# Last-block PSUM bank reassignment and an earlier output projection for the next-to-last block

A Trainium2 kernel in raw Bass, reviewed for correctness before it was run.

## The reference

~~~python
import numpy as np
import jax
import jax.numpy as jnp
def _softmax(x, axis=-1):
    return jax.nn.softmax(x, axis=axis)
def _gelu(x):
    return jax.nn.gelu(x, approximate=True)
def _silu(x):
    return jax.nn.silu(x)
def _sigmoid(x):
    return jax.nn.sigmoid(x)
def _layernorm(x, axis=-1, eps=1e-05):
    m = jnp.mean(x, axis=axis, keepdims=True)
    v = jnp.var(x, axis=axis, keepdims=True)
    return (x - m) / jnp.sqrt(v + eps)
def _scatter_add(tgt, idx, src, axis=0):
    return tgt.at[idx].add(src)
def _segment_sum(src, seg, n):
    return jax.ops.segment_sum(src, seg, n)
kernel_name = 'mk_recurrent_d1_jaxref_r8_a6aeac'
def setup_inputs(seed: int=0):
    np.random.seed(seed)
    _w = jnp.asarray
    def _L0_attn_setup():
        import math
        import jax, jax.numpy as jnp
        import numpy as np
        HIDDEN = 128
        NUM_LAYERS = 24
        LAYER_ID = 4
        def _time_params():
            h = HIDDEN
            ratio_0_to_1 = LAYER_ID / (NUM_LAYERS - 1)
            ratio_1_to_almost_0 = 1.0 - LAYER_ID / NUM_LAYERS
            zigzag = 0.5 * (jnp.arange(1, h + 1) % 3 - 1)
            time_first = jnp.full(h, math.log(0.3)) + zigzag
            idx = jnp.arange(0, h)
            time_decay = -5 + 8 * (idx / (h - 1)) ** (0.7 + 1.3 * ratio_0_to_1)
            x = jnp.arange(h) / h
            time_mix_key = jnp.power(x, ratio_1_to_almost_0)
            time_mix_value = time_mix_key + 0.3 * ratio_0_to_1
            time_mix_receptance = jnp.power(x, 0.5 * ratio_1_to_almost_0)
            return (time_decay.astype(jnp.float32), time_first.astype(jnp.float32), time_mix_key.astype(jnp.float32), time_mix_value.astype(jnp.float32), time_mix_receptance.astype(jnp.float32))
        def _wkv(time_decay, time_first, k, v):
            B, T, H = k.shape
            td = -jnp.exp(time_decay.astype(jnp.float32))
            tf = time_first.astype(jnp.float32)
            kT = jnp.swapaxes(k, 0, 1).astype(jnp.float32)
            vT = jnp.swapaxes(v, 0, 1).astype(jnp.float32)
            def step(carry, kv):
                num, den, mx = carry
                ck, cv = kv
                max_out = jnp.maximum(mx, ck + tf)
                e1 = jnp.exp(mx - max_out)
                e2 = jnp.exp(ck + tf - max_out)
                out = (e1 * num + e2 * cv) / (e1 * den + e2)
                max_st = jnp.maximum(mx + td, ck)
                e1s = jnp.exp(mx + td - max_st)
                e2s = jnp.exp(ck - max_st)
                return ((e1s * num + e2s * cv, e1s * den + e2s, max_st), out)
            init = (jnp.zeros((B, H), jnp.float32), jnp.zeros((B, H), jnp.float32), jnp.full((B, H), -1e+38, jnp.float32))
            _, outT = jax.lax.scan(step, init, (kT, vT))
            return jnp.swapaxes(outT, 0, 1).astype(k.dtype)
        key = jax.random.key(seed)
        k0, k1, k2, k3, k4 = jax.random.split(key, 5)
        B, T, H = (4, 512, HIDDEN)
        td, tf, tmk, tmv, tmr = _time_params()
        scale = 0.02
        return {'hidden': jax.random.normal(k0, (B, T, H), dtype=jnp.float32), 'Wk': jax.random.normal(k1, (H, H), dtype=jnp.float32) * scale, 'Wv': jax.random.normal(k2, (H, H), dtype=jnp.float32) * scale, 'Wr': jax.random.normal(k3, (H, H), dtype=jnp.float32) * scale, 'Wo': jax.random.normal(k4, (H, H), dtype=jnp.float32) * scale, 'time_decay': td, 'time_first': tf, 'time_mix_key': tmk, 'time_mix_value': tmv, 'time_mix_receptance': tmr}
    _L0_attn_in = _L0_attn_setup()
    def _L0_ffn_setup():
        import jax, jax.numpy as jnp
        import numpy as np
        B, S, D, F, E = (2, 256, 128, 512, 8)
        LN_EPS = 1e-05
        def _xavier(key, shape, fan_in, fan_out):
            a = np.sqrt(6.0 / (fan_in + fan_out))
            return jax.random.uniform(key, shape, jnp.float32, -a, a)
        key = jax.random.key(seed)
        ks = jax.random.split(key, 8)
        tgt = jax.random.normal(ks[0], (B, S, D), jnp.float32)
        router_w = _xavier(ks[1], (E, D), D, E)
        router_b = jnp.zeros((E,), jnp.float32)
        w1 = _xavier(ks[2], (E, D, F), D, F)
        b1 = jnp.zeros((E, F), jnp.float32)
        w2 = _xavier(ks[3], (E, F, D), F, D)
        b2 = jnp.zeros((E, D), jnp.float32)
        gamma = jnp.ones((D,), jnp.float32)
        beta = jnp.zeros((D,), jnp.float32)
        return {'tgt': tgt, 'router_w': router_w, 'router_b': router_b, 'w1': w1, 'b1': b1, 'w2': w2, 'b2': b2, 'gamma': gamma, 'beta': beta}
    _L0_ffn_in = _L0_ffn_setup()
    _d = {'L0_attn_hidden': _L0_attn_in['hidden'], 'L0_attn_Wk': _L0_attn_in['Wk'], 'L0_attn_Wv': _L0_attn_in['Wv'], 'L0_attn_Wr': _L0_attn_in['Wr'], 'L0_attn_Wo': _L0_attn_in['Wo'], 'L0_attn_time_decay': _L0_attn_in['time_decay'], 'L0_attn_time_first': _L0_attn_in['time_first'], 'L0_attn_time_mix_key': _L0_attn_in['time_mix_key'], 'L0_attn_time_mix_value': _L0_attn_in['time_mix_value'], 'L0_attn_time_mix_receptance': _L0_attn_in['time_mix_receptance'], 'L0_ffn_router_w': _L0_ffn_in['router_w'], 'L0_ffn_router_b': _L0_ffn_in['router_b'], 'L0_ffn_w1': _L0_ffn_in['w1'], 'L0_ffn_b1': _L0_ffn_in['b1'], 'L0_ffn_w2': _L0_ffn_in['w2'], 'L0_ffn_b2': _L0_ffn_in['b2'], 'L0_ffn_gamma': _L0_ffn_in['gamma'], 'L0_ffn_beta': _L0_ffn_in['beta']}
    _x0 = _d['L0_attn_hidden']
    _d['L0_attn_hidden'] = jax.random.normal(jax.random.fold_in(jax.random.key(seed), 1), (8, 512, 128), dtype=_x0.dtype)
    del _x0
    return _d
def reference(L0_attn_hidden, L0_attn_Wk, L0_attn_Wv, L0_attn_Wr, L0_attn_Wo, L0_attn_time_decay, L0_attn_time_first, L0_attn_time_mix_key, L0_attn_time_mix_value, L0_attn_time_mix_receptance, L0_ffn_router_w, L0_ffn_router_b, L0_ffn_w1, L0_ffn_b1, L0_ffn_w2, L0_ffn_b2, L0_ffn_gamma, L0_ffn_beta):
    def _L0_attn_ref(hidden, Wk, Wv, Wr, Wo, time_decay, time_first, time_mix_key, time_mix_value, time_mix_receptance):
        import math
        import jax, jax.numpy as jnp
        import numpy as np
        HIDDEN = 128
        NUM_LAYERS = 24
        LAYER_ID = 4
        def _time_params():
            h = HIDDEN
            ratio_0_to_1 = LAYER_ID / (NUM_LAYERS - 1)
            ratio_1_to_almost_0 = 1.0 - LAYER_ID / NUM_LAYERS
            zigzag = 0.5 * (jnp.arange(1, h + 1) % 3 - 1)
            time_first = jnp.full(h, math.log(0.3)) + zigzag
            idx = jnp.arange(0, h)
            time_decay = -5 + 8 * (idx / (h - 1)) ** (0.7 + 1.3 * ratio_0_to_1)
            x = jnp.arange(h) / h
            time_mix_key = jnp.power(x, ratio_1_to_almost_0)
            time_mix_value = time_mix_key + 0.3 * ratio_0_to_1
            time_mix_receptance = jnp.power(x, 0.5 * ratio_1_to_almost_0)
            return (time_decay.astype(jnp.float32), time_first.astype(jnp.float32), time_mix_key.astype(jnp.float32), time_mix_value.astype(jnp.float32), time_mix_receptance.astype(jnp.float32))
        def _wkv(time_decay, time_first, k, v):
            B, T, H = k.shape
            td = -jnp.exp(time_decay.astype(jnp.float32))
            tf = time_first.astype(jnp.float32)
            kT = jnp.swapaxes(k, 0, 1).astype(jnp.float32)
            vT = jnp.swapaxes(v, 0, 1).astype(jnp.float32)
            def step(carry, kv):
                num, den, mx = carry
                ck, cv = kv
                max_out = jnp.maximum(mx, ck + tf)
                e1 = jnp.exp(mx - max_out)
                e2 = jnp.exp(ck + tf - max_out)
                out = (e1 * num + e2 * cv) / (e1 * den + e2)
                max_st = jnp.maximum(mx + td, ck)
                e1s = jnp.exp(mx + td - max_st)
                e2s = jnp.exp(ck - max_st)
                return ((e1s * num + e2s * cv, e1s * den + e2s, max_st), out)
            init = (jnp.zeros((B, H), jnp.float32), jnp.zeros((B, H), jnp.float32), jnp.full((B, H), -1e+38, jnp.float32))
            _, outT = jax.lax.scan(step, init, (kT, vT))
            return jnp.swapaxes(outT, 0, 1).astype(k.dtype)
        shifted = jnp.pad(hidden, ((0, 0), (1, 0), (0, 0)))[:, :-1]
        k_in = hidden * time_mix_key + shifted * (1 - time_mix_key)
        v_in = hidden * time_mix_value + shifted * (1 - time_mix_value)
        r_in = hidden * time_mix_receptance + shifted * (1 - time_mix_receptance)
        k = k_in @ Wk
        v = v_in @ Wv
        r = jax.nn.sigmoid(r_in @ Wr)
        rwkv = _wkv(time_decay, time_first, k, v)
        return r * rwkv @ Wo
    def _L0_ffn_ref(tgt, router_w, router_b, w1, b1, w2, b2, gamma, beta):
        import jax, jax.numpy as jnp
        import numpy as np
        B, S, D, F, E = (2, 256, 128, 512, 8)
        LN_EPS = 1e-05
        def _xavier(key, shape, fan_in, fan_out):
            a = np.sqrt(6.0 / (fan_in + fan_out))
            return jax.random.uniform(key, shape, jnp.float32, -a, a)
        logits = jnp.einsum('bsd,ed->bse', tgt, router_w) + router_b
        rw = jax.nn.softmax(logits, axis=-1)
        rw = jnp.zeros_like(rw).at[..., 0].set(1.0)
        h = jax.nn.relu(jnp.einsum('bsd,edf->besf', tgt, w1) + b1[None, :, None, :])
        eo = jnp.einsum('besf,efd->besd', h, w2) + b2[None, :, None, :]
        tgt2 = jnp.einsum('besd,bse->bsd', eo, rw)
        x = tgt + tgt2
        mean = jnp.mean(x, axis=-1, keepdims=True)
        var = jnp.mean(jnp.square(x - mean), axis=-1, keepdims=True)
        return (x - mean) * jax.lax.rsqrt(var + LN_EPS) * gamma + beta
    x = L0_attn_hidden
    xn = _layernorm(x, axis=-1)
    s = _L0_attn_ref(xn, L0_attn_Wk, L0_attn_Wv, L0_attn_Wr, L0_attn_Wo, L0_attn_time_decay, L0_attn_time_first, L0_attn_time_mix_key, L0_attn_time_mix_value, L0_attn_time_mix_receptance)
    g = _silu(_L0_ffn_ref(xn, L0_ffn_router_w, L0_ffn_router_b, L0_ffn_w1, L0_ffn_b1, L0_ffn_w2, L0_ffn_b2, L0_ffn_gamma, L0_ffn_beta))
    x = x + s * g
    return x
_drawn_inputs = setup_inputs
def setup_inputs(seed=0):
    import zlib
    import numpy as np
    out = dict(_drawn_inputs(seed))
    spreads = {'L0_ffn_router_b': (0.0, 0.1),
     'L0_ffn_b1': (0.0, 0.8),
     'L0_ffn_b2': (0.0, 2.0),
     'L0_ffn_gamma': (1.0, 0.6),
     'L0_ffn_beta': (0.0, 0.8)}
    factors = {'L0_attn_Wk': 8.0,
     'L0_attn_Wv': 6.932,
     'L0_attn_Wr': 8.0,
     'L0_attn_Wo': 7.011,
     'L0_attn_time_decay': 8.0,
     'L0_attn_time_first': 8.0,
     'L0_attn_time_mix_key': 8.0,
     'L0_attn_time_mix_value': 8.0,
     'L0_attn_time_mix_receptance': 8.0,
     'L0_ffn_w1': 8.0,
     'L0_ffn_w2': 8.0}
    for name, (base, spread) in spreads.items():
        noise = np.random.default_rng([zlib.crc32(name.encode()), seed]).standard_normal(out[name].shape)
        drawn = base * np.exp(spread * noise) if base else spread * noise
        out[name] = jnp.asarray(drawn.astype(out[name].dtype))
    for name, factor in factors.items():
        out[name] = (out[name] * factor).astype(out[name].dtype)
    return out
~~~

## The kernel before

This version passed the check below.

~~~python
from contextlib import ExitStack
import concourse.bass as bass
from concourse import mybir
FP32 = mybir.dt.float32
FP32R = mybir.dt.float32r
ALU = mybir.AluOpType
ACT = mybir.ActivationFunctionType
LN_EPS = 1e-5
MX_START = -1e38
WARM_UP = 11
LN_EXP_TABLES = "natural_log_exp_and_others"
TANH_TABLES = "exp_and_others"
VECTORS = ["mk", "mv", "mr", "decay", "tf", "gamma", "beta", "b2"]
SQUARES = ["k", "v", "r", "o"]
def build_block(nc, x, vectors, squares, w1, w2, out):
    B, T, H = x.shape
    P = 128
    NT = T // P
    F = w1.shape[1]
    NF = F // P
    assert H == P and T == 512 and NT * P == T and NF * P == F
    x_rows = x.rearrange("b (j p) c -> b p j c", p=P)
    out_rows = out.rearrange("b (j p) c -> b p j c", p=P)
    HALVES = [slice(0, NT // 2), slice(NT // 2, NT)]
    HALF_COLS = [slice(0, T // 2), slice(T // 2, T)]
    B1_COLUMN = len(VECTORS)
    NV = B1_COLUMN + NF
    COLUMN = {name: n for n, name in enumerate(VECTORS)}
    with ExitStack() as ctx:
        def sb(name, *shape, dt=FP32):
            return ctx.enter_context(nc.sbuf_tensor(name, list(shape), dt))
        def bank(name, *shape):
            return ctx.enter_context(nc.psum_tensor(name, [P, *shape], FP32))
        ident = sb("ident", P, P)
        center = sb("center", P, P, dt=FP32R)
        averager = sb("averager", P, P)
        vec = sb("vec", P, NV)
        one_minus = sb("one_minus", P, 3)
        neg_td = sb("neg_td", P, 1)
        td = sb("td", P, 1)
        half_neg_td = sb("half_neg_td", P, 1)
        half_neg_tf = sb("half_neg_tf", P, 1)
        half_affine = sb("half_affine", P, 2)
        cb2 = sb("cb2", P, 1)
        w_in = sb("w_in", P, len(SQUARES), P)
        w_now = [[sb(f"w_now_{part}_{n}", P, P, dt=FP32R) for part in ("hi", "lo")] for n in "kvr"]
        w_before = [[sb(f"w_before_{part}_{n}", P, P, dt=FP32R) for part in ("hi", "lo")] for n in "kvr"]
        wo_half = sb("wo_half", P, P)
        w1_in = sb("w1_in", P, F)
        w1_parts = [sb(f"w1_{part}", P, F, dt=FP32R) for part in ("hi", "lo")]
        w2_in = sb("w2_in", P, NF, P)
        w2_sum = sb("w2_sum", P, NF)
        w2_mean = sb("w2_mean", P, NF)
        w2_c = sb("w2_c", P, NF, P)
        eps = sb("eps", P, NT)
        minus_mean = sb("minus_mean", P, P)
        minus_half = sb("minus_half", P, NT)
        x_sb = sb("x_sb", P, B * T)
        stats1 = sb("stats1", P, NT, 6)
        mv1 = sb("mv1", P, NT, 2)
        ve1 = sb("ve1", P, NT)
        rstd1 = sb("rstd1", P, NT)
        xn = sb("xn", P, NT, P)
        xT_hi = sb("xT_hi", P, 1 + T, dt=FP32R)
        xT_lo = sb("xT_lo", P, 1 + T, dt=FP32R)
        mx = sb("mx", P, 1 + T)
        gap = sb("gap", P, T)
        gap_min = sb("gap_min", P, T)
        gap_max = sb("gap_max", P, T)
        e_keep = sb("e_keep", P, T)
        e_new = sb("e_new", P, T)
        den = sb("den", P, 1 + T)
        ln_den = sb("ln_den", P, T)
        rel = sb("rel", P, T)
        th_g = sb("th_g", P, T)
        th_a = sb("th_a", P, T)
        keep = sb("keep", P, 1 + T)
        v_sb = sb("v_sb", P, 1 + T)
        dv = sb("dv", P, T)
        dev = sb("dev", P, T)
        adev = sb("adev", P, T)
        wkv = sb("wkv", P, T)
        th_r = sb("th_r", P, T)
        gated = sb("gated", P, T)
        hid = sb("hid", P, NF, T)
        sq = sb("sq", P, T)
        ln_var = sb("ln_var", P, T)
        rstd2 = sb("rstd2", P, T)
        zn = sb("zn", P, T)
        yh = sb("yh", P, T)
        th_y = sb("th_y", P, T)
        sy = sb("sy", P, T)
        prod = sb("prod", P, T)
        res = sb("res", P, NT, P)
        res_end = sb("res_end", P, NT, P)
        ps_x = bank("ps_x", T)
        ps_k = bank("ps_k", T)
        ps_v = bank("ps_v", T)
        ps_r = bank("ps_r", T)
        ps_up = [bank(f"ps_up{i}", T) for i in range(2)]
        ps_z = bank("ps_z", T)
        ps_s = bank("ps_s", NT, P)
        z_end, var_end, rows_end = [ps_z, ps_k], [ps_x, ps_up[0]], [ps_r, ps_v]
        s_end = ps_up[1]
        def sem(name):
            return ctx.enter_context(nc.semaphore(name))
        got = {n: sem(f"got_{n}") for n in
               ["x0_0", "x0_1", "x1", "x_rest", "vec", "squares", "w1", "w2"]}
        prep = {n: sem(f"prep_{n}") for n in
                ["ident0", "ident", "consts", "center", "edges", "one_minus",
                 "neg_td", "cols", "b2_mean", "w_hi_k", "w_hi_v", "w_hi_r", "w_lo_k", "w_lo_v", "w_lo_r",
                 "w1_hi", "w1_lo", "wo", "w2_sum", "w2_mean", "w2"]}
        STEPS = (["bn1", "aggr1", "ve1", "rstd1", "norm1", "T", "xT_hi", "xT_lo", "k", "v", "r", "v_sb",
                  "mx", "gap", "gap_min", "gap_max", "e_new", "e_keep", "den", "ln_den", "rel",
                  "th_g", "th_a", "keep", "dv", "dev", "adev", "wkv", "th_r", "gated", "s"]
                 + [f"up{f}" for f in range(NF)] + [f"hid{f}" for f in range(NF)]
                 + ["cx", "z", "sq", "var", "ln_var", "rstd2", "zn", "yh", "th_y", "sy", "prod", "back", "res"])
        done = {n: sem(f"done_{n}") for n in STEPS}
        end = {n: sem(f"end_{n}") for n in
               ["z", "sq", "var", "ln_var", "rstd2", "zn", "yh", "th_y", "sy", "s", "prod", "back", "res"]}
        stats_seen = sem("stats_seen")
        stored = sem("stored")
        stored_end = sem("stored_end")
        def after(eng, step, count):
            if not (isinstance(count, int) and count <= 0):
                eng.wait_ge(done[step], count)
        def counts(eng, b):
            if isinstance(b, int):
                return lambda k: b + k + 1
            regs = {k: eng.snap(b + k + 1) for k in (-2, -1, 0, 1)}
            return lambda k: regs[k]
        def run(eng, body):
            def whole(b):
                body(b, ahead=True, now=True, behind=True, last=True)
            for b in (0, 1):
                body(b, ahead=True, now=True, behind=b >= 1, last=False)
            with eng.Fori(2, B - 1) as b:
                whole(b)
            body(B - 1, ahead=False, now=True, behind=True, last=True)
        def ready(eng, b, waits, name, count):
            if isinstance(b, int) and b == 0:
                eng.wait_ge(waits[name], count)
        def x_tile(b, j):
            return x_sb[:, bass.ds(b * T + j * P, P)]
        def column(name):
            return vec[:, COLUMN[name]:COLUMN[name] + 1]
        block = ctx.enter_context(nc.Block())
        @block.sync
        def _(sp):
            for h, tiles in enumerate(HALVES):
                sp.dma_start(x_sb[:, tiles.start * P:tiles.stop * P].rearrange("p (j c) -> p j c", c=P),
                             x_rows[0][:, tiles, :]).then_inc(got[f"x0_{h}"], 16)
            sp.dma_start(w1_in[:, :], w1).then_inc(got["w1"], 16)
            sp.dma_start(x_sb[:, T:2 * T].rearrange("p (j c) -> p j c", c=P), x_rows[1]).then_inc(got["x1"], 16)
            sp.dma_start(w2_in[:, :, :], w2.rearrange("(f p) c -> p f c", p=P)).then_inc(got["w2"], 16)
            with sp.Fori(2, B) as b:
                sp.dma_start(x_sb[:, bass.ds(b * T, T)].rearrange("p (j c) -> p j c", c=P),
                             x_rows[bass.ds(b, 1)].squeeze(0)).then_inc(got["x_rest"], 16)
            sp.sem_inc(stored, 16)
            with sp.Fori(0, B - 1) as b:
                sp.wait_ge(done["res"], b + 1)
                sp.dma_start(out_rows[bass.ds(b, 1)].squeeze(0), res[:, :, :]).then_inc(stored, 16)
            for h, tiles in enumerate(HALVES):
                sp.wait_ge(end["res"], h + 1)
                sp.dma_start(out_rows[B - 1][:, tiles, :], res_end[:, tiles, :]).then_inc(stored_end, 16)
            sp.wait_ge(stored, 16 * B)
            sp.wait_ge(stored_end, 16 * len(HALVES))
        @block.gpsimd
        def _(pool):
            pool.memset(ident[:, :], 0.0).then_inc(prep["ident0"], 1)
            pool.wait_ge(prep["ident0"], 1)
            pool.affine_select(out=ident[:, :], in_=ident[:, :], compare_op=ALU.not_equal, fill=1.0,
                               base=0, pattern=[[-1, P]], channel_multiplier=1).then_inc(prep["ident"], 1)
            pool.memset(minus_half[:, :], -0.5).then_inc(prep["consts"], 1)
            pool.memset(eps[:, :], LN_EPS).then_inc(prep["consts"], 1)
            pool.memset(averager[:, :], 1.0 / H).then_inc(prep["consts"], 1)
            pool.memset(minus_mean[:, :], -1.0 / H).then_inc(prep["consts"], 1)
            pool.wait_ge(prep["consts"], 4)
            pool.affine_select(out=center[:, :], in_=minus_mean[:, :], compare_op=ALU.not_equal, fill=1.0 - 1.0 / H,
                               base=0, pattern=[[-1, P]], channel_multiplier=1).then_inc(prep["center"], 1)
            def inverse_std(c, k):
                after(pool, "aggr1", c(k))
                after(pool, "norm1", c(k - 1))
                pool.tensor_tensor(ve1[:, :], mv1[:, :, 1], eps[:, :], ALU.add).then_inc(done["ve1"], 1)
                after(pool, "ve1", c(k))
                pool.tensor_tensor(rstd1[:, :], ve1[:, :], minus_half[:, :], ALU.pow).then_inc(done["rstd1"], 1)
            pool.wait_ge(got["w2"], 16)
            pool.wait_ge(prep["w2_sum"], 1)
            pool.tensor_scalar(w2_mean[:, :], w2_sum[:, :], 1.0 / H, None, ALU.mult).then_inc(prep["w2_mean"], 1)
            pool.wait_ge(prep["w2_mean"], 1)
            pool.tensor_tensor(w2_c[:, :, :], w2_in[:, :, :], w2_mean[:, :].unsqueeze(2).to_broadcast([P, NF, P]),
                               ALU.subtract).then_inc(prep["w2"], 1)
            inverse_std(counts(pool, 0), 1)
            with pool.Fori(1, B - 1) as b:
                inverse_std(counts(pool, b), 1)
        @block.scalar
        def _(act):
            act.dma_start(vec[:, :], vectors).then_inc(got["vec"], 16)
            act.dma_start(w_in[:, :, :], squares).then_inc(got["squares"], 16)
            act.preload_act_table_set(LN_EXP_TABLES)
            def split_hi(n, dst, scale):
                return act.activation(dst[:, :], w_in[:, n, :], ACT.Copy, scale=scale)
            def evac_xT(c, k):
                after(act, "T", c(k))
                for reader in [f"up{f}" for f in range(NF)] + ["cx", "v", "r"]:
                    after(act, reader, c(k - 1))
                act.activation(xT_hi[:, 1:], ps_x[:, :], ACT.Copy).then_inc(done["xT_hi"], 1)
            def hidden(c, f):
                after(act, f"up{f}", c(0))
                after(act, "z", c(-1))
                act.activation(hid[:, f, :], ps_up[f % 2][:, :], ACT.Relu,
                               bias=vec[:, B1_COLUMN + f:B1_COLUMN + f + 1]).then_inc(done[f"hid{f}"], 1)
            def square_first_half():
                act.wait_ge(end["z"], 1)
                after(act, "var", B - 1)
                act.activation(sq[:, HALF_COLS[0]], z_end[0][:, HALF_COLS[0]], ACT.Square,
                               bias=cb2[:, :]).then_inc(end["sq"], 1)
            def body(b, ahead, now, behind, last):
                c = counts(act, b)
                if behind:
                    after(act, "z", c(-1))
                    after(act, "var", c(-2))
                    act.activation(sq[:, :], ps_z[:, :], ACT.Square, bias=cb2[:, :]).then_inc(done["sq"], 1)
                    after(act, "var", c(-1))
                    after(act, "rstd2", c(-2))
                    act.activation(ln_var[:, :], ps_x[:, :], ACT.Ln, bias=eps[:, 0:1]).then_inc(done["ln_var"], 1)
                    after(act, "ln_var", c(-1))
                    after(act, "zn", c(-2))
                    act.activation(rstd2[:, :], ln_var[:, :], ACT.Exp, scale=-0.5).then_inc(done["rstd2"], 1)
                first = isinstance(b, int) and b == 0
                ending = isinstance(b, int) and b == B - 1
                if first:
                    hidden(c, 0)
                if now:
                    after(act, "gap_min", c(0))
                    after(act, "den", c(-1))
                    act.activation(e_new[:, :], gap_min[:, :], ACT.Exp, bias=neg_td[:, :]).then_inc(done["e_new"], 1)
                    after(act, "gap_max", c(0))
                    act.activation(e_keep[:, :], gap_max[:, :], ACT.Exp, bias=td[:, :], scale=-1.0).then_inc(done["e_keep"], 1)
                    after(act, "v", c(0))
                    after(act, "dv", c(-1))
                    act.activation(v_sb[:, 1:], ps_v[:, :], ACT.Copy).then_inc(done["v_sb"], 1)
                    if not first:
                        hidden(c, 0)
                    hidden(c, 1)
                    after(act, "den", c(0))
                    after(act, "rel", c(-1))
                    act.activation(ln_den[:, :], den[:, 0:T], ACT.Ln).then_inc(done["ln_den"], 1)
                act.preload_act_table_set(TANH_TABLES)
                if first or ending:
                    hidden(c, 2)
                if now:
                    after(act, "rel", c(0))
                    after(act, "keep", c(-1))
                    act.activation(th_g[:, :], rel[:, :], ACT.Tanh, bias=half_neg_td[:, :], scale=0.5).then_inc(done["th_g"], 1)
                if ending:
                    hidden(c, 3)
                if behind:
                    after(act, "yh", c(-1))
                    after(act, "sy", c(-2))
                    act.activation(th_y[:, :], yh[:, :], ACT.Tanh).then_inc(done["th_y"], 1)
                if now:
                    after(act, "adev", c(-1))
                    act.activation(th_a[:, :], rel[:, :], ACT.Tanh, bias=half_neg_tf[:, :], scale=-0.5).then_inc(done["th_a"], 1)
                    if not (first or ending):
                        hidden(c, 2)
                if ahead and not first:
                    evac_xT(c, 1)
                if now:
                    if not ending:
                        hidden(c, 3)
                    if first:
                        evac_xT(c, 1)
                    after(act, "r", c(0))
                    after(act, "gated", c(-1))
                    if ending:
                        square_first_half()
                    act.activation(th_r[:, :], ps_r[:, :], ACT.Tanh, scale=0.5).then_inc(done["th_r"], 1)
                    if not ending:
                        act.preload_act_table_set(LN_EXP_TABLES)
            first = counts(act, 0)
            act.wait_ge(prep["consts"], 4)
            after(act, "aggr1", first(0))
            act.activation(ve1[:, :], mv1[:, :, 1], ACT.Ln, bias=eps[:, 0:1]).then_inc(done["ve1"], 1)
            after(act, "ve1", first(0))
            act.activation(rstd1[:, :], ve1[:, :], ACT.Exp, scale=-0.5).then_inc(done["rstd1"], 1)
            act.wait_ge(got["vec"], 16)
            act.activation(neg_td[:, :], column("decay"), ACT.Exp).then_inc(prep["neg_td"], 1)
            act.wait_ge(got["squares"], 16)
            act.wait_ge(prep["one_minus"], 1)
            for n, name in enumerate("kvr"):
                if name == "r":
                    act.wait_ge(prep["edges"], 7)
                    evac_xT(first, 0)
                split_hi(n, w_now[n][0], vec[:, n:n + 1]).then_inc(prep["w_hi_" + name], 1)
                split_hi(n, w_before[n][0], one_minus[:, n:n + 1]).then_inc(prep["w_hi_" + name], 1)
            act.wait_ge(got["w1"], 16)
            act.activation(w1_parts[0][:, :], w1_in[:, :], ACT.Copy).then_inc(prep["w1_hi"], 1)
            act.activation(wo_half[:, :], w_in[:, SQUARES.index("o"), :], ACT.Copy, scale=0.5).then_inc(prep["wo"], 1)
            act.wait_ge(prep["cols"], 5)
            run(act, body)
            act.preload_act_table_set(LN_EXP_TABLES)
            act.wait_ge(end["var"], 1)
            after(act, "rstd2", B - 1)
            act.activation(ln_var[:, HALF_COLS[0]], var_end[0][:, HALF_COLS[0]], ACT.Ln, bias=eps[:, 0:1]).then_inc(end["ln_var"], 1)
            act.wait_ge(end["z"], 2)
            act.activation(sq[:, HALF_COLS[1]], z_end[1][:, HALF_COLS[1]], ACT.Square, bias=cb2[:, :]).then_inc(end["sq"], 1)
            act.wait_ge(end["ln_var"], 1)
            after(act, "zn", B - 1)
            act.activation(rstd2[:, HALF_COLS[0]], ln_var[:, HALF_COLS[0]], ACT.Exp, scale=-0.5).then_inc(end["rstd2"], 1)
            act.wait_ge(end["var"], 2)
            act.activation(ln_var[:, HALF_COLS[1]], var_end[1][:, HALF_COLS[1]], ACT.Ln, bias=eps[:, 0:1]).then_inc(end["ln_var"], 1)
            act.wait_ge(end["ln_var"], 2)
            act.activation(rstd2[:, HALF_COLS[1]], ln_var[:, HALF_COLS[1]], ACT.Exp, scale=-0.5).then_inc(end["rstd2"], 1)
            act.preload_act_table_set(TANH_TABLES)
            after(act, "sy", B - 1)
            for h, cols in enumerate(HALF_COLS):
                act.wait_ge(end["yh"], h + 1)
                act.activation(th_y[:, cols], yh[:, cols], ACT.Tanh).then_inc(end["th_y"], 1)
        @block.tensor
        def _(pe):
            def transposes(c, k):
                after(pe, "norm1", c(k))
                after(pe, "xT_hi", c(k - 1))
                after(pe, "xT_lo", c(k - 1))
                after(pe, "ln_var", c(k - 2))
                for j in range(NT):
                    ins = pe.transpose(ps_x[:, j * P:(j + 1) * P], xn[:, j, :], ident[:, :])
                ins.then_inc(done["T"], 1)
            def high_passes(dst, weights, shift, start):
                hi, lo = weights
                pe.matmul(dst, hi, xT_hi[:, shift:shift + T], start=start, stop=False)
                pe.matmul(dst, lo, xT_hi[:, shift:shift + T], start=False, stop=False)
            def low_pass(dst, weights, shift, stop):
                return pe.matmul(dst, weights[0], xT_lo[:, shift:shift + T], start=False, stop=stop)
            def mixed(c, k, name, dst, readers):
                n = "kvr".index(name)
                now, before = ([part[:, :] for part in parts[n]] for parts in (w_now, w_before))
                after(pe, "xT_hi", c(k))
                for reader in readers:
                    after(pe, reader, c(k - 1))
                high_passes(dst[:, :], now, 1, True)
                high_passes(dst[:, :], before, 0, False)
                after(pe, "xT_lo", c(k))
                low_pass(dst[:, :], now, 1, False)
                low_pass(dst[:, :], before, 0, True).then_inc(done[name], 1)
            def up(c, f):
                after(pe, f"hid{(f - 2) % NF}", c(0 if f >= 2 else -1))
                chunk = [part[:, f * P:(f + 1) * P] for part in w1_parts]
                high_passes(ps_up[f % 2][:, :], chunk, 1, True)
                low_pass(ps_up[f % 2][:, :], chunk, 1, True).then_inc(done[f"up{f}"], 1)
            def project_out(c):
                after(pe, "gated", c(-1))
                after(pe, "res", c(-2))
                pe.wait_ge(prep["wo"], 1)
                pe.matmul(ps_s[:, :, :].rearrange("p j c -> p (j c)"), wo_half[:, :], gated[:, :],
                          start=True, stop=True).then_inc(done["s"], 1)
            def body(b, ahead, now, behind, last):
                c = counts(pe, b)
                ending = isinstance(b, int) and b == B - 1
                if behind:
                    after(pe, "sq", c(-1))
                    for reader in ("xT_hi", "xT_lo"):
                        after(pe, reader, c(0 if now else -1))
                    pe.matmul(ps_x[:, :], averager[:, :], sq[:, :], start=True, stop=True).then_inc(done["var"], 1)
                if now:
                    ready(pe, b, prep, "w_hi_v", 2)
                    ready(pe, b, prep, "w_lo_v", 2)
                    mixed(c, 0, "v", ps_v, ["v_sb", "dv", "wkv"])
                    ready(pe, b, prep, "w1_hi", 1)
                    ready(pe, b, prep, "w1_lo", 1)
                    up(c, 0)
                    ready(pe, b, prep, "cols", 5)
                    up(c, 1)
                    ready(pe, b, prep, "w_hi_r", 2)
                    ready(pe, b, prep, "w_lo_r", 2)
                    mixed(c, 0, "r", ps_r, ["th_r"])
                if last:
                    after(pe, "prod", c(-2))
                    for j in range(NT):
                        ins = pe.transpose(ps_s[:, j, :], prod[:, j * P:(j + 1) * P], ident[:, :])
                    ins.then_inc(done["back"], 1)
                if now:
                    up(c, 2)
                    up(c, 3)
                    after(pe, "zn", c(-1))
                    after(pe, "sq", c(-1))
                if now and not ending:
                    ready(pe, b, prep, "center", 1)
                    pe.matmul(ps_z[:, :], center[:, :], xT_hi[:, 1:], start=True, stop=False)
                    pe.matmul(ps_z[:, :], center[:, :], xT_lo[:, 1:], start=False, stop=False).then_inc(done["cx"], 1)
                    for f in range(NF):
                        if f == 1 and ahead:
                            transposes(c, 1)
                        if f == 2 and behind:
                            project_out(c)
                        after(pe, f"hid{f}", c(0))
                        ready(pe, b, prep, "w2", 1)
                        ins = pe.matmul(ps_z[:, :], w2_c[:, f, :], hid[:, f, :], start=False, stop=(f == NF - 1))
                    ins.then_inc(done["z"], 1)
                if ahead:
                    mixed(c, 1, "k", ps_k, ["mx", "gap"])
            pe.wait_ge(prep["ident"], 1)
            for _ in range(WARM_UP):
                ins = pe.matmul(ps_z[:, 0:P], ident[:, :], ident[:, :], start=True, stop=True)
            first = counts(pe, 0)
            pe.wait_ge(got["vec"], 16)
            pe.wait_ge(prep["consts"], 4)
            pe.matmul(ps_up[1][:, 0:1], averager[:, :], column("b2"), start=True, stop=True).then_inc(prep["b2_mean"], 1)
            transposes(first, 0)
            pe.wait_ge(prep["w_hi_k"], 2)
            pe.wait_ge(prep["w_lo_k"], 2)
            pe.wait_ge(prep["edges"], 7)
            mixed(first, 0, "k", ps_k, [])
            run(pe, body)
            def down(h, chunks):
                if 0 in chunks:
                    for start, xT in ((True, xT_hi), (False, xT_lo)):
                        pe.matmul(z_end[h][:, HALF_COLS[h]], center[:, :],
                                  xT[:, 1 + HALF_COLS[h].start:1 + HALF_COLS[h].stop], start=start, stop=False)
                for f in chunks:
                    after(pe, f"hid{f}", B)
                    ins = pe.matmul(z_end[h][:, HALF_COLS[h]], w2_c[:, f, :], hid[:, f, HALF_COLS[h]],
                                    start=False, stop=(f == NF - 1))
                if NF - 1 in chunks:
                    ins.then_inc(end["z"], 1)
            def variance(h):
                pe.wait_ge(end["sq"], h + 1)
                pe.matmul(var_end[h][:, HALF_COLS[h]], averager[:, :], sq[:, HALF_COLS[h]],
                          start=True, stop=True).then_inc(end["var"], 1)
            after(pe, "sq", B - 1)
            after(pe, "zn", B - 1)
            after(pe, "mx", B)
            after(pe, "gap", B)
            down(0, range(NF))
            down(1, range(NF // 2))
            for reader, count in (("ln_var", B - 1), ("xT_hi", B), ("xT_lo", B), ("hid2", B)):
                after(pe, reader, count)
            variance(0)
            down(1, range(NF // 2, NF))
            project_out(counts(pe, B - 1))
            variance(1)
            after(pe, "prod", B - 1)
            for j in range(NT):
                ins = pe.transpose(ps_s[:, j, :], prod[:, j * P:(j + 1) * P], ident[:, :])
            ins.then_inc(done["back"], 1)
            after(pe, "gated", B)
            after(pe, "hid3", B)
            pe.matmul(s_end[:, :], wo_half[:, :], gated[:, :], start=True, stop=True).then_inc(end["s"], 1)
            for reader in ("th_r", "v_sb", "dv", "wkv"):
                after(pe, reader, B)
            for h, tiles in enumerate(HALVES):
                pe.wait_ge(end["prod"], h + 1)
                for j in range(tiles.start, tiles.stop):
                    ins = pe.transpose(rows_end[h][:, j * P:(j + 1) * P], prod[:, j * P:(j + 1) * P], ident[:, :])
                ins.then_inc(end["back"], 1)
        @block.vector
        def _(dve):
            def stats(c, k, b, tiles):
                if 0 in tiles:
                    after(dve, "norm1", c(k - 1))
                for j in tiles:
                    ins = dve.bn_stats(stats1[:, j, :], x_tile(b + k, j))
                if NT - 1 in tiles:
                    ins.then_inc(done["bn1"], 1)
            def aggregate(c, k):
                after(dve, "ve1", c(k - 1))
                after(dve, "bn1", c(k))
                dve.sem_inc(stats_seen, 1)
                for j in range(NT):
                    ins = dve.bn_aggr(mv1[:, j, :], stats1[:, j, :])
                ins.then_inc(done["aggr1"], 1)
            def normalise(c, k, b):
                after(dve, "rstd1", c(k))
                after(dve, "T", c(k - 1))
                for j in range(NT):
                    ins = dve.tensor_scalar(xn[:, j, :], x_tile(b + k, j), mv1[:, j, 0:1], rstd1[:, j:j + 1],
                                            ALU.subtract, ALU.mult)
                ins.then_inc(done["norm1"], 1)
            def low_part(c, k):
                after(dve, "xT_hi", c(k))
                dve.tensor_tensor(xT_lo[:, 1:], ps_x[:, :], xT_hi[:, 1:].bitcast(FP32),
                                  ALU.subtract).then_inc(done["xT_lo"], 1)
            def gate(c):
                after(dve, "wkv", c(0))
                after(dve, "th_r", c(0))
                after(dve, "s", c(-1))
                dve.scalar_tensor_tensor(gated[:, :], th_r[:, :], 1.0, wkv[:, :],
                                         ALU.add, ALU.mult).then_inc(done["gated"], 1)
            def add_input(c, b):
                after(dve, "back", c(-2))
                dve.wait_ge(stored, (b - 1) * 16)
                dve.tensor_tensor(res[:, :, :], ps_s[:, :, :],
                                  x_sb[:, bass.ds((b - 2) * T, T)].rearrange("p (j c) -> p j c", c=P),
                                  ALU.add).then_inc(done["res"], 1)
            def body(b, ahead, now, behind, last):
                c = counts(dve, b)
                first = isinstance(b, int) and b == 0
                ending = isinstance(b, int) and b == B - 1
                if now:
                    after(dve, "k", c(0))
                    after(dve, "gap", c(-1))
                    dve.tensor_tensor_scan(mx[:, 1:], td[:, 0:1].to_broadcast([P, T]), ps_k[:, :], MX_START,
                                           ALU.add, ALU.max).then_inc(done["mx"], 1)
                if ahead:
                    ready(dve, b, got, "x1", 16)
                    if isinstance(b, int) and b == 1:
                        dve.wait_ge(got["x_rest"], 16 * (B - 2))
                    stats(c, 1, b, (0,))
                if now:
                    after(dve, "mx", c(0))
                    dve.tensor_tensor(gap[:, :], ps_k[:, :], mx[:, 0:T], ALU.subtract).then_inc(done["gap"], 1)
                    after(dve, "gap", c(0))
                    after(dve, "e_new", c(-1))
                    dve.tensor_scalar(gap_min[:, :], gap[:, :], td[:, :], None, ALU.min).then_inc(done["gap_min"], 1)
                    after(dve, "e_keep", c(-1))
                    dve.tensor_scalar(gap_max[:, :], gap[:, :], td[:, :], None, ALU.max).then_inc(done["gap_max"], 1)
                if ahead:
                    stats(c, 1, b, (1, 2, 3))
                    aggregate(c, 1)
                if behind:
                    after(dve, "rstd2", c(-1))
                    after(dve, "z", c(-1))
                    after(dve, "yh", c(-2))
                    dve.scalar_tensor_tensor(zn[:, :], ps_z[:, :], cb2[:, :], rstd2[:, :],
                                             ALU.add, ALU.mult).then_inc(done["zn"], 1)
                if now:
                    after(dve, "e_new", c(0))
                    after(dve, "e_keep", c(0))
                    after(dve, "ln_den", c(-1))
                    dve.tensor_tensor_scan(den[:, 1:], e_keep[:, :], e_new[:, :], 1.0,
                                           ALU.mult, ALU.add).then_inc(done["den"], 1)
                if behind:
                    after(dve, "zn", c(-1))
                    after(dve, "th_y", c(-2))
                    after(dve, "sy", c(-2))
                    dve.tensor_scalar(yh[:, :], zn[:, :], half_affine[:, 0:1], half_affine[:, 1:2],
                                      ALU.mult, ALU.add).then_inc(done["yh"], 1)
                if now:
                    after(dve, "v_sb", c(0))
                    after(dve, "dev", c(-1))
                    dve.tensor_tensor(dv[:, :], ps_v[:, :], v_sb[:, 0:T], ALU.subtract).then_inc(done["dv"], 1)
                    if first:
                        normalise(c, 1, b)
                    after(dve, "ln_den", c(0))
                    after(dve, "th_g", c(-1))
                    after(dve, "th_a", c(-1))
                    dve.tensor_tensor(rel[:, :], gap[:, :], ln_den[:, :], ALU.subtract).then_inc(done["rel"], 1)
                if ahead and not first:
                    normalise(c, 1, b)
                if now:
                    after(dve, "th_g", c(0))
                    after(dve, "dev", c(-1))
                    dve.tensor_scalar(keep[:, 1:], th_g[:, :], -0.5, 0.5, ALU.mult, ALU.add).then_inc(done["keep"], 1)
                if last:
                    add_input(c, b)
                if now:
                    after(dve, "dv", c(0))
                    after(dve, "keep", c(0))
                    after(dve, "adev", c(-1))
                    dve.tensor_tensor_scan(dev[:, :], keep[:, 0:T], dv[:, :], 0.0,
                                           ALU.mult, ALU.add).then_inc(done["dev"], 1)
                if behind:
                    after(dve, "th_y", c(-1))
                    after(dve, "yh", c(-1))
                    after(dve, "prod", c(-2))
                    dve.scalar_tensor_tensor(sy[:, :], th_y[:, :], 1.0, yh[:, :],
                                             ALU.add, ALU.mult).then_inc(done["sy"], 1)
                if now:
                    after(dve, "dev", c(0))
                    after(dve, "th_a", c(0))
                    after(dve, "wkv", c(-1))
                    dve.scalar_tensor_tensor(adev[:, :], th_a[:, :], 1.0, dev[:, :],
                                             ALU.add, ALU.mult).then_inc(done["adev"], 1)
                if ahead:
                    low_part(c, 1)
                if now:
                    after(dve, "adev", c(0))
                    after(dve, "gated", c(-1))
                    dve.scalar_tensor_tensor(wkv[:, :], adev[:, :], -0.5, ps_v[:, :],
                                             ALU.mult, ALU.add).then_inc(done["wkv"], 1)
                if ending:
                    gate(c)
                if behind:
                    after(dve, "sy", c(-1))
                    after(dve, "s", c(-1))
                    after(dve, "back", c(-2))
                    dve.tensor_tensor(prod[:, :], ps_s[:, :, :].rearrange("p j c -> p (j c)"), sy[:, :],
                                      ALU.mult).then_inc(done["prod"], 1)
                if not ending:
                    gate(c)
            for tile, value in ((mx, MX_START), (den, 1.0), (keep, 0.0), (v_sb, 0.0)):
                dve.memset(tile[:, 0:1], value).then_inc(prep["edges"], 1)
            for tile in (xT_hi, xT_lo):
                dve.memset(tile[:, 0:1].bitcast(FP32), 0.0).then_inc(prep["edges"], 1)
            dve.memset(td[:, :], 0.0).then_inc(prep["edges"], 1)
            first = counts(dve, 0)
            for h, tiles in enumerate(HALVES):
                dve.wait_ge(got[f"x0_{h}"], 16)
                stats(first, 0, 0, range(tiles.start, tiles.stop))
            aggregate(first, 0)
            dve.wait_ge(got["vec"], 16)
            dve.tensor_scalar(one_minus[:, :], vec[:, 0:3], -1.0, 1.0, ALU.mult, ALU.add).then_inc(prep["one_minus"], 1)
            def split_lo(n, weights, scale, name):
                dve.scalar_tensor_tensor(weights[n][1][:, :], w_in[:, n, :], scale,
                                         weights[n][0][:, :].bitcast(FP32),
                                         ALU.mult, ALU.subtract).then_inc(prep["w_lo_" + name], 1)
            def split_lo_both(name):
                n = "kvr".index(name)
                dve.wait_ge(prep["w_hi_" + name], 2)
                split_lo(n, w_now, vec[:, n:n + 1], name)
                split_lo(n, w_before, one_minus[:, n:n + 1], name)
            normalise(first, 0, 0)
            dve.wait_ge(prep["one_minus"], 1)
            dve.wait_ge(got["squares"], 16)
            split_lo_both("k")
            dve.wait_ge(prep["neg_td"], 1)
            dve.tensor_scalar(td[:, :], neg_td[:, :], -1.0, None, ALU.mult).then_inc(prep["cols"], 1)
            dve.tensor_scalar(half_neg_td[:, :], neg_td[:, :], 0.5, None, ALU.mult).then_inc(prep["cols"], 1)
            dve.tensor_scalar(half_neg_tf[:, :], column("tf"), -0.5, None, ALU.mult).then_inc(prep["cols"], 1)
            dve.tensor_scalar(half_affine[:, :], vec[:, COLUMN["gamma"]:COLUMN["gamma"] + 2], 0.5, None,
                              ALU.mult).then_inc(prep["cols"], 1)
            dve.wait_ge(prep["b2_mean"], 1)
            dve.tensor_tensor(cb2[:, :], column("b2"), ps_up[1][:, 0:1], ALU.subtract).then_inc(prep["cols"], 1)
            dve.wait_ge(got["w2"], 16)
            dve.tensor_reduce(w2_sum[:, :], w2_in[:, :, :], mybir.AxisListType.X, ALU.add).then_inc(prep["w2_sum"], 1)
            low_part(first, 0)
            split_lo_both("v")
            dve.wait_ge(prep["w1_hi"], 1)
            dve.tensor_tensor(w1_parts[1][:, :], w1_in[:, :], w1_parts[0][:, :].bitcast(FP32),
                              ALU.subtract).then_inc(prep["w1_lo"], 1)
            split_lo_both("r")
            dve.wait_ge(prep["cols"], 5)
            run(dve, body)
            after(dve, "yh", B - 1)
            after(dve, "th_y", B - 1)
            after(dve, "sy", B - 1)
            for h, cols in enumerate(HALF_COLS):
                dve.wait_ge(end["rstd2"], h + 1)
                dve.scalar_tensor_tensor(zn[:, cols], z_end[h][:, cols], cb2[:, :], rstd2[:, cols],
                                         ALU.add, ALU.mult).then_inc(end["zn"], 1)
                dve.wait_ge(end["zn"], h + 1)
                dve.tensor_scalar(yh[:, cols], zn[:, cols], half_affine[:, 0:1], half_affine[:, 1:2],
                                  ALU.mult, ALU.add).then_inc(end["yh"], 1)
            add_input(counts(dve, B), B)
            after(dve, "prod", B - 1)
            after(dve, "back", B - 1)
            dve.wait_ge(end["s"], 1)
            for h, cols in enumerate(HALF_COLS):
                dve.wait_ge(end["th_y"], h + 1)
                dve.scalar_tensor_tensor(sy[:, cols], th_y[:, cols], 1.0, yh[:, cols],
                                         ALU.add, ALU.mult).then_inc(end["sy"], 1)
                dve.wait_ge(end["sy"], h + 1)
                dve.tensor_tensor(prod[:, cols], s_end[:, cols], sy[:, cols], ALU.mult).then_inc(end["prod"], 1)
            for h, (tiles, cols) in enumerate(zip(HALVES, HALF_COLS)):
                dve.wait_ge(end["back"], h + 1)
                dve.tensor_tensor(res_end[:, tiles, :], rows_end[h][:, cols].rearrange("p (j c) -> p j c", c=P),
                                  x_sb[:, (B - 1) * T + cols.start:(B - 1) * T + cols.stop].rearrange(
                                      "p (j c) -> p j c", c=P), ALU.add).then_inc(end["res"], 1)
_VECTORS = ["L0_attn_time_mix_key", "L0_attn_time_mix_value", "L0_attn_time_mix_receptance",
            "L0_attn_time_decay", "L0_attn_time_first", "L0_ffn_gamma", "L0_ffn_beta"]
_SQUARES = ["L0_attn_Wk", "L0_attn_Wv", "L0_attn_Wr", "L0_attn_Wo"]
def kernel(**inputs):
    import numpy as np
    import concourse.bacc as bacc
    from concourse import mybir as mb
    from concourse.bass_utils import run_bass_kernel_spmd
    nc = bacc.Bacc("TRN2", target_bir_lowering=False, num_devices=1)
    a = {name: np.asarray(value) for name, value in inputs.items()}
    x = a["L0_attn_hidden"]
    channels = x.shape[2]
    columns = [a[name] for name in _VECTORS] + [a["L0_ffn_b2"][0], *a["L0_ffn_b1"][0].reshape(-1, channels)]
    arrays = {
        "x": x,
        "vectors": np.stack(columns, axis=1),
        "squares": np.stack([a[name] for name in _SQUARES], axis=1),
        "w1": a["L0_ffn_w1"][0],
        "w2": a["L0_ffn_w2"][0],
    }
    arrays = {name: np.ascontiguousarray(value) for name, value in arrays.items()}
    args = [nc.dram_tensor(name, value.shape, mb.dt.from_np(value.dtype), kind="ExternalInput").ap()
            for name, value in arrays.items()]
    args.append(nc.dram_tensor("block_out", x.shape, mb.dt.float32, kind="ExternalOutput").ap())
    build_block(nc, *args)
    r = run_bass_kernel_spmd(nc, [arrays], core_ids=[0])
    return r.results[0]["block_out"]
~~~

## The change

The change shortens the end of the kernel by issuing the output projection of block B-2 inside the last body rather than in the tail. It lands in `ps_k`, which is free once `mx` and `gap` of the last block have read it, so the vector engine can form `prod` earlier. The second half of the last feed-forward accumulation moves from `ps_k` to the bank of `ps_s`. The transposed rows of block B-2 then return through `ps_k`, and `gate` follows `multiply` in every body.

~~~diff
--- before.py
+++ after.py
@@ -98,10 +98,12 @@
         ps_v = bank("ps_v", T)
         ps_r = bank("ps_r", T)
         ps_up = [bank(f"ps_up{i}", T) for i in range(2)]
         ps_z = bank("ps_z", T)
-        ps_s = bank("ps_s", NT, P)
-        z_end, var_end, rows_end = [ps_z, ps_k], [ps_x, ps_up[0]], [ps_r, ps_v]
+        ps_s_cols = bank("ps_s", T)
+        ps_s = ps_s_cols[:, :].rearrange("p (j c) -> p j c", c=P)
+        ps_k_rows = ps_k[:, :].rearrange("p (j c) -> p j c", c=P)
+        z_end, var_end, rows_end = [ps_z, ps_s_cols], [ps_x, ps_up[0]], [ps_r, ps_v]
         s_end = ps_up[1]
         def sem(name):
             return ctx.enter_context(nc.semaphore(name))
         got = {n: sem(f"got_{n}") for n in
@@ -348,13 +350,14 @@
                 after(pe, f"hid{(f - 2) % NF}", c(0 if f >= 2 else -1))
                 chunk = [part[:, f * P:(f + 1) * P] for part in w1_parts]
                 high_passes(ps_up[f % 2][:, :], chunk, 1, True)
                 low_pass(ps_up[f % 2][:, :], chunk, 1, True).then_inc(done[f"up{f}"], 1)
-            def project_out(c):
+            def project_out(c, dst=ps_s_cols):
                 after(pe, "gated", c(-1))
-                after(pe, "res", c(-2))
+                if dst is ps_s_cols:
+                    after(pe, "res", c(-2))
                 pe.wait_ge(prep["wo"], 1)
-                pe.matmul(ps_s[:, :, :].rearrange("p j c -> p (j c)"), wo_half[:, :], gated[:, :],
+                pe.matmul(dst[:, :], wo_half[:, :], gated[:, :],
                           start=True, stop=True).then_inc(done["s"], 1)
             def body(b, ahead, now, behind, last):
                 c = counts(pe, b)
                 ending = isinstance(b, int) and b == B - 1
@@ -384,9 +387,13 @@
                     up(c, 2)
                     up(c, 3)
                     after(pe, "zn", c(-1))
                     after(pe, "sq", c(-1))
-                if now and not ending:
+                if ending:
+                    after(pe, "mx", B)
+                    after(pe, "gap", B)
+                    project_out(c, ps_k)
+                elif now:
                     ready(pe, b, prep, "center", 1)
                     pe.matmul(ps_z[:, :], center[:, :], xT_hi[:, 1:], start=True, stop=False)
                     pe.matmul(ps_z[:, :], center[:, :], xT_lo[:, 1:], start=False, stop=False).then_inc(done["cx"], 1)
                     for f in range(NF):
@@ -429,21 +436,19 @@
                 pe.matmul(var_end[h][:, HALF_COLS[h]], averager[:, :], sq[:, HALF_COLS[h]],
                           start=True, stop=True).then_inc(end["var"], 1)
             after(pe, "sq", B - 1)
             after(pe, "zn", B - 1)
-            after(pe, "mx", B)
-            after(pe, "gap", B)
             down(0, range(NF))
+            after(pe, "res", B - 2)
             down(1, range(NF // 2))
             for reader, count in (("ln_var", B - 1), ("xT_hi", B), ("xT_lo", B), ("hid2", B)):
                 after(pe, reader, count)
             variance(0)
             down(1, range(NF // 2, NF))
-            project_out(counts(pe, B - 1))
             variance(1)
             after(pe, "prod", B - 1)
             for j in range(NT):
-                ins = pe.transpose(ps_s[:, j, :], prod[:, j * P:(j + 1) * P], ident[:, :])
+                ins = pe.transpose(ps_k_rows[:, j, :], prod[:, j * P:(j + 1) * P], ident[:, :])
             ins.then_inc(done["back"], 1)
             after(pe, "gated", B)
             after(pe, "hid3", B)
             pe.matmul(s_end[:, :], wo_half[:, :], gated[:, :], start=True, stop=True).then_inc(end["s"], 1)
@@ -480,18 +485,24 @@
             def low_part(c, k):
                 after(dve, "xT_hi", c(k))
                 dve.tensor_tensor(xT_lo[:, 1:], ps_x[:, :], xT_hi[:, 1:].bitcast(FP32),
                                   ALU.subtract).then_inc(done["xT_lo"], 1)
+            def multiply(c, source, behind=True):
+                if behind:
+                    after(dve, "sy", c(-1))
+                    after(dve, "s", c(-1))
+                    after(dve, "back", c(-2))
+                    dve.tensor_tensor(prod[:, :], source[:, :], sy[:, :], ALU.mult).then_inc(done["prod"], 1)
             def gate(c):
                 after(dve, "wkv", c(0))
                 after(dve, "th_r", c(0))
                 after(dve, "s", c(-1))
                 dve.scalar_tensor_tensor(gated[:, :], th_r[:, :], 1.0, wkv[:, :],
                                          ALU.add, ALU.mult).then_inc(done["gated"], 1)
-            def add_input(c, b):
+            def add_input(c, b, rows=ps_s):
                 after(dve, "back", c(-2))
                 dve.wait_ge(stored, (b - 1) * 16)
-                dve.tensor_tensor(res[:, :, :], ps_s[:, :, :],
+                dve.tensor_tensor(res[:, :, :], rows,
                                   x_sb[:, bass.ds((b - 2) * T, T)].rearrange("p (j c) -> p j c", c=P),
                                   ALU.add).then_inc(done["res"], 1)
             def body(b, ahead, now, behind, last):
                 c = counts(dve, b)
@@ -565,8 +576,10 @@
                     after(dve, "yh", c(-1))
                     after(dve, "prod", c(-2))
                     dve.scalar_tensor_tensor(sy[:, :], th_y[:, :], 1.0, yh[:, :],
                                              ALU.add, ALU.mult).then_inc(done["sy"], 1)
+                if ending:
+                    multiply(c, ps_k)
                 if now:
                     after(dve, "dev", c(0))
                     after(dve, "th_a", c(0))
                     after(dve, "wkv", c(-1))
@@ -578,18 +591,11 @@
                     after(dve, "adev", c(0))
                     after(dve, "gated", c(-1))
                     dve.scalar_tensor_tensor(wkv[:, :], adev[:, :], -0.5, ps_v[:, :],
                                              ALU.mult, ALU.add).then_inc(done["wkv"], 1)
-                if ending:
-                    gate(c)
-                if behind:
-                    after(dve, "sy", c(-1))
-                    after(dve, "s", c(-1))
-                    after(dve, "back", c(-2))
-                    dve.tensor_tensor(prod[:, :], ps_s[:, :, :].rearrange("p j c -> p (j c)"), sy[:, :],
-                                      ALU.mult).then_inc(done["prod"], 1)
                 if not ending:
-                    gate(c)
+                    multiply(c, ps_s_cols, behind)
+                gate(c)
             for tile, value in ((mx, MX_START), (den, 1.0), (keep, 0.0), (v_sb, 0.0)):
                 dve.memset(tile[:, 0:1], value).then_inc(prep["edges"], 1)
             for tile in (xT_hi, xT_lo):
                 dve.memset(tile[:, 0:1].bitcast(FP32), 0.0).then_inc(prep["edges"], 1)
@@ -641,9 +647,9 @@
                                          ALU.add, ALU.mult).then_inc(end["zn"], 1)
                 dve.wait_ge(end["zn"], h + 1)
                 dve.tensor_scalar(yh[:, cols], zn[:, cols], half_affine[:, 0:1], half_affine[:, 1:2],
                                   ALU.mult, ALU.add).then_inc(end["yh"], 1)
-            add_input(counts(dve, B), B)
+            add_input(counts(dve, B), B, ps_k_rows)
             after(dve, "prod", B - 1)
             after(dve, "back", B - 1)
             dve.wait_ge(end["s"], 1)
             for h, cols in enumerate(HALF_COLS):
~~~

## The check

The check is the build for the chip, then a run in the instruction-level simulator with its race detector on. The run must end, and the outputs must be finite and agree with the reference within bounds. The ways it can end:

A. it passes
B. a data race: two accesses to the same memory (SBUF, PSUM or DRAM) that nothing orders, a PSUM bank conflict among them
C. a semaphore race: a wait that different increments can meet, or an increment or clear that is not ordered with a wait and can change what the wait sees
D. deadlock or hang: instructions wait on each other for ever, whether the build finds the cycle, the simulator stops, or the run times out
E. NaN or inf turns up in an output or on the way
F. wrong values: finite, but they differ from the reference by more than the check allows
G. a read of memory that was never written or still holds another tile's data, or an access out of bounds
H. the build refuses the kernel: no space, an operand or instruction that the hardware rules do not allow, or a check of the builder such as low-precision accumulation
I. the chip stops the program with an error

## The review, before the run

Take B = 8. Counts at the start of the last body (b = 7) are `s` = 6, `prod` = 6, `back` = 5, `res` = 5, `k` = 8 and `gated` = 7.

**`ps_k`, the bank with the most new uses.**
- `mixed(c, 1, "k", ...)` in body 6 writes the keys of block 7. Only the `mx` scan and the `gap` subtract read them.
- `project_out(c, ps_k)` comes after `after(pe, "mx", B)` and `after(pe, "gap", B)`, so both reads are finished. Skipping the `res` wait is right, because that wait protects only `ps_s_cols`.
- The projection raises `s` to 7. `multiply(c, ps_k)` waits for `c(-1)` = 7, reads the bank and raises `prod` to 7.
- The tail transposes into `ps_k_rows` wait for `prod` 7 and raise `back` to 7.
- `add_input(counts(dve, B), B, ps_k_rows)` waits for `c(-2)` = 7. Nothing writes `ps_k` afterwards.

**`ps_s_cols`.**
- In body 7 the transposes of block 5 wait for `prod` 6, then raise `back` to 6. `add_input` reads them and raises `res` to 6: five trips of `Fori(2, 7)` plus the last body.
- `after(pe, "res", B - 2)` waits for exactly 6 before `down(1, ...)` starts its accumulation there.
- Between the two parts of `down(1, ...)` only `variance(0)` issues, into `ps_x`. No other `start=True` clears the written bits of this bank (the Trainium skill, "PSUM — Partial Sum Buffer").
- ScalarE reads the bank after `end["z"]` 2. VectorE reads it after `end["rstd2"]` 2, which follows that ScalarE read. No two engines meet on the bank.

**`gated`, `prod`, `sy`.**
- The projection reads `gated` of block 6. `gate` overwrites it only after `s` ≥ 7.
- `multiply` overwrites `prod` after `back` ≥ 6, when the transposes of block 5 have read it. The tail waits for `prod` 7 and `back` 7 before writing `prod` and `sy` again.
- In bodies 0 to 6 the order of multiply and gate is as before. With `behind` false, `multiply` emits nothing.

**Deadlock, the place that deserves the least trust: the early `multiply` in the last DVE body.** It stops DVE until `s` = 7, before `adev`, `wkv` and `gate`.
- PE needs `hid0` and `hid1` at 8, `zn` at 7, `mx` and `gap` at 8, and `gated` at 7. On DVE, `mx`, `gap` and `zn` of this body precede `multiply`, and `gated` 7 belongs to body 6.
- ScalarE reaches `hid0` and `hid1` after `e_new`, `e_keep` and `v_sb`, which need `gap_min`, `gap_max` and `v`. None depends on `adev` or later DVE work.
- `sy` before `multiply` needs `th_y` 7, which ScalarE issues after `hid2`, `th_g` and `hid3`. Those need `up2`, `rel` and `up3`, all available.
- `square_first_half` needs `end["z"]` 1, from `down(0, ...)`. That needs only `hid0` to `hid3` at 8 plus `sq` and `zn` at 7.
- `res` 6 precedes `multiply` on DVE and needs `back` 6 and `stored` ≥ 96, which is the initial 16 plus five stores. The new PE wait therefore closes no cycle.
- The tail `add_input` needs `back` 7, which follows `variance(1)`. That depends on ScalarE's second square, not on later DVE work.

**Semaphores.** `s`, `prod`, `back` and `res` each have one incrementing engine and each reaches 7. The moved `project_out` replaces the tail call, so `s` gains no extra increment.

**Build and shapes.** There are still eight one-bank PSUM tensors. `ps_s` and `ps_k_rows` are contiguous rearranged views that are then sliced, as `x_rows` already is. Matmul outputs stay at 512 fp32 or below. Each DVE instruction takes one tensor input from PSUM. `dst is ps_s_cols` compares the handle with itself on the default path.

**Values and uninitialised reads.** Every element read from the reassigned banks is written first: the projection and the four transposes cover all of `ps_k`, and `down(1, ...)` covers the half of `ps_s_cols` that is read. The arithmetic is the same as before, and `x_sb` for the tail add is still block 6.

A 92%, B 3%, C 1%, D 2%, E 0.3%, F 0.7%, G 0.3%, H 0.6%, I 0.1%.

Forecast: A

## The result

The version passed the check.

## Which parts matter

Each of these was run through the same check:

- the change without its part at lines 582 to 645 (from `if ending:`) of the kernel before: failed with a data race ("PsumBankConflict: PSUM bank conflict (core 0): DVE READ(ps_s) and the earlier PE WRITE(ps_s) both use PSUM bank 7, partitions 0-31, and nothing orders them: the earlier instruction is PE instruction #377 and engine DVE is only synchronized with PE instructions through #370. Two engines may not access one 2048-byte PSUM bank within the same 32-partition quadrant at the same time, reads included and whether or not their bytes overlap (here partitions 0-127 on PE and 0-127 on DVE): the bank is one single-ported RAM per partition and the hardware does not ar")

## Why

The riskiest step is the second half of the last accumulation moving into the `ps_s` bank. In the last body, B = 8 and b = 7. `add_input(c, b)` reads `ps_s` there and raises `res` to 6: five trips of `Fori(2, B - 1)` plus this body. In the tail, `after(pe, "res", B - 2)` waits for 6 before the first `down(1, ...)` writes the bank.

From that read on, VectorE must stay out of the bank until the accumulation is finished. The change arranges this by dropping the product from `ps_s` in the last body; `if ending: multiply(c, ps_k)` forms the product of block 6 from the other bank instead. VectorE returns only for `zn`, behind `end["rstd2"]` 2. That follows ScalarE's square of the second half, which waits for `end["z"]` 2.

The run with a part left out supports this. It restored the old tail of the body, with `prod` computed from `ps_s`, and the old `add_input(counts(dve, B), B)`. The early `multiply(c, ps_k)` stands before those lines and stayed, so the last body formed `prod` twice. The tool reported `DVE READ(ps_s)` against an earlier `PE WRITE(ps_s)` in bank 7, with DVE synchronized only through PE instruction #370 and the write at #377.

In the passing version VectorE reads the second half in `zn` with no wait of its own on `end["z"]`, so the tool follows waits through other engines. Before the restored product, `gate` waits for `th_r` at 8, which ScalarE issues after `square_first_half`, behind `end["z"]` 1. So #370 should be the last matmul of `down(0, range(NF))`, and #377 a matmul of `down(1, ...)`: the last one if waits carry no instruction number (4 matmuls, one of `variance(0)`, then 2), or the last of its first part if each wait has a number. The reader would be the restored `prod` product: `s` at 7 and `back` at 6 are already met, and neither covers the new accumulation. The numbering is inferred.

Other places, none of them run with a slip of its own:

- **The wait on `res`.** Without it, `down(1, ...)` could start while `add_input` still reads the bank. `down(0, ...)` waits for `hid3`, and the chain behind that reaches DVE only as far as `rel`, which precedes `add_input`.
- **The projection's place.** The old call stood right after the second part of `down(1, ...)`. Had it kept both its place and its destination, it would have overwritten the finished sum, and none of its waits covers the reads of that sum by ScalarE and VectorE. With `start=True` a matmul overwrites instead of adding, as the Trainium skill ("PSUM — Partial Sum Buffer") states.
- **`ps_k`.** The projection waits for `mx` and `gap` at B. These waits are also implied: `up(c, 2)` waits for `hid0` at 8, and ScalarE issues `hid0` after `e_new`, which needs `gap_min`, which needs `gap`. So omitting them need not break anything.
- **The transposes into `ps_k_rows`.** `after(pe, "prod", B - 1)` does two jobs. It makes `prod` ready, and it shows that `multiply` has finished reading the same bank. Transposing earlier would lose both.
- **`gated` and `prod`.** `gate` waits for `s` at 7, so the projection has read block 6. `multiply` waits for `back` at 6, so the transposes of block 5 have read `prod`.
- **The tail rows.** `add_input(counts(dve, B), B, ps_k_rows)` must name the new bank. With the default `ps_s` it would be ordered but would read the wrong contents. The left-out part included this line, but the race was reported first.
- **Deadlock.** In DVE's last body, `rel` comes first, then `add_input`, `sy` and `multiply`. ScalarE issues `th_g`, which waits for `rel`, before `th_y`, which `sy` needs. If `sy` and `multiply` stood before `rel`, DVE would wait for `th_y` while ScalarE waited for `rel`. In the code as written PE needs nothing from DVE past `multiply` before it raises `s` to 7.

The evidence does not settle whether each wait is needed, or whether the change saves time.

## On a chip

The simulator models a bank conflict as a failure, and the Trainium skill ("PSUM — Partial Sum Buffer") says the chip neither arbitrates nor stalls such accesses, so the ordering should matter there too. No run on a chip is shown, so agreement with the reference there and any gain in time remain open.

## The review in hindsight

The forecast was right. What decided it was counting `res` to "exactly 6 before `down(1, ...)` starts its accumulation there" and finding that VectorE returns to the bank only after `end["rstd2"]` 2. The deadlock trace of the early `multiply` was also sound.

One real gap: the `ps_s_cols` section never states that the `prod` product of the last body no longer reads this bank. The run with that part left out failed on a DVE read of `ps_s`, so this removal is a condition the ordering rests on. The review mentions the new source only under `ps_k`. Its text gave the least trust to deadlock, though its odds put a data race first among the failures; the only failure shown is a conflict on the `ps_s` bank, listed second.

For `ps_k` it credits the waits on `mx` and `gap`; these hold, but the chain through `hid0` already orders the two reads before the projection.

## What to carry to other kernels

When a PSUM bank gets a new job near the end of a kernel, list every remaining reader of its old job in program order. Check that the new writer waits, directly or through other engines, for the last of them on each engine. A reader whose waits are all met by earlier work can still meet the new write, as the run with the old product left in place showed. The writer's new wait and the removal of late readers belong together.
